# A change to a kernel

A Trainium2 kernel in raw Bass. Each change is traced through the code before it is run; then its result is given, and at the end why.

## The inputs

From the reference program:

~~~python
kernel_name = 'mk_decoder_preln_d2_seqx_r8_04e0b0'
~~~

The reference program's inputs, by name, type and shape:

~~~text
x: float32 [1, 1024, 128]
ctx_768: float32 [1, 6404, 96]
mask_BxS2_bf1: bool [1, 6404]
L0_attn_qkv_w: float32 [384, 128]
L0_attn_q_norm_w: float32 [128]
L0_attn_k_norm_w: float32 [128]
L0_attn_lr_proj_w: float32 [12, 128]
L0_attn_lr_proj_b: float32 [12]
L0_attn_w0: float32 [4, 64, 32]
L0_attn_w1: float32 [4, 32, 64]
L0_attn_w2: float32 [4, 64, 32]
L0_xattn_Wq: float32 [128, 128]
L0_xattn_bq: float32 [128]
L0_xattn_Wk: float32 [96, 128]
L0_xattn_bk: float32 [128]
L0_xattn_Wv: float32 [96, 128]
L0_xattn_bv: float32 [128]
L0_xattn_Wo: float32 [128, 128]
L0_xattn_bo: float32 [128]
L0_ffn_router_w: float32 [160, 128]
L0_ffn_expert_bias: float32 [160]
L0_ffn_w_gate: float32 [160, 64, 128]
L0_ffn_w_down: float32 [160, 128, 64]
L0_ffn_w_gate_shared: float32 [64, 128]
L0_ffn_w_down_shared: float32 [128, 64]
L1_attn_in_proj_w: float32 [128, 512]
L1_attn_conv_w: float32 [256, 4]
L1_attn_conv_b: float32 [256]
L1_attn_x_proj_w: float32 [256, 40]
L1_attn_dt_proj_w: float32 [8, 256]
L1_attn_dt_proj_b: float32 [256]
L1_attn_A_log: float32 [256, 16]
L1_attn_D: float32 [256]
L1_attn_out_proj_w: float32 [256, 128]
L1_attn_ln_g: float32 [128]
L1_attn_ln_b: float32 [128]
L1_xattn_g_norm: float32 [128]
L1_xattn_Wq: float32 [128, 512]
L1_xattn_Wkv: float32 [96, 1024]
L1_xattn_null_kv: float32 [2, 64]
L1_xattn_q_scale: float32 [64]
L1_xattn_k_scale: float32 [64]
L1_xattn_Wo: float32 [512, 128]
L1_xattn_g_out: float32 [128]
L1_ffn_router_gate: float32 [8, 128]
L1_ffn_w_gate: float32 [8, 512, 128]
L1_ffn_router_up: float32 [8, 128]
L1_ffn_w_up: float32 [8, 512, 128]
L1_ffn_router_down: float32 [8, 512]
L1_ffn_w_down: float32 [8, 128, 512]
~~~

## The kernel

This version passes the check below. Parts that the changes do not touch are left out, as marked.

~~~python
import numpy as np
import concourse.bass as bass
from concourse import mybir
from contextlib import ExitStack
P = 128
TOKENS = 1024
TILES = TOKENS // P
D = 128
F32 = mybir.dt.float32
BF16 = mybir.dt.bfloat16
FP16 = mybir.dt.float16
U8 = mybir.dt.uint8
# ... lines 13 to 18 left out
        self.engine, self.semaphore, self.count, self.turn = engine, semaphore, 0, 0
# ... lines 20 to 51 left out
CHUNKS = TOKENS // CHUNK
# ... lines 53 to 77 left out
def opening_stage(nc, k, d):
    with ExitStack() as ctx:
        sb = lambda name, shape, dt=F32: ctx.enter_context(nc.sbuf_tensor("a_" + name, shape, dt))
        ps = lambda name, shape: ctx.enter_context(nc.psum_tensor("a_" + name, shape, F32))
        sem = lambda name: k.semaphore("a_" + name)
# ... lines 83 to 110 left out
        xn, xnT = sb("xn", [P, TILES, D]), sb("xnT", [P, TOKENS])
# ... lines 112 to 120 left out
        qT, kT, vT = sb("qT", [P, TOKENS]), sb("kT", [P, TOKENS]), sb("vT", [P, TOKENS])
# ... lines 122 to 127 left out
        A, bA, M = sb("A", [P, 3, P]), sb("bA", [P, 3, P]), sb("M", [P, 3, P])
# ... lines 129 to 132 left out
        B = [ps(f"b{i}", [P, 512]) for i in range(4)]
# ... lines 134 to 139 left out
        summed, rooted, scaled, kn_done, nulled, lo_done, k0_split, split = [
            sem(n) for n in ("summed", "rooted", "scaled", "kn_done", "nulled", "lo_done", "k0_split", "split")]
# ... lines 142 to 154 left out
        s_A, s_Asb, s_A2, s_M, s_XTp, s_Xp = sem("A"), sem("Asb"), sem("A2"), sem("M"), sem("XTp"), sem("Xp")
# ... lines 156 to 164 left out
        with nc.Block() as block:
# ... lines 166 to 208 left out
            def _(e):
# ... lines 210 to 216 left out
                def context():
                    e.wait_ge(null_sum, 1)
                    finish(G.tensor_tensor(nroot[:], nsum[:], mhalf[:, 0:8], ALU.pow), null_root)
                    for tick in range(TICKS):
# ... lines 221 to 223 left out
                        if 0 <= t < KVT:
                            part = lambda i: k0_parts[t // 2 % 2][:, i, P * (t % 2):P * (t % 2) + P]
                            e.wait_ge(k0_done, t + 1)
                            finish(G.tensor_tensor(kr[:], kf[:], part(0), ALU.subtract), split)
                            finish(G.tensor_tensor(part(1), kr[:], zeros[:, 0:P], ALU.add), split)
                            finish(G.tensor_tensor(kf[:], kr[:], part(1), ALU.subtract), split)
# ... lines 230 to 272 left out
            def _(e):
                ACTIVATE = nc.scalar.activation
                def context():
# ... lines 276 to 278 left out
                    for tick in range(TICKS):
                        t = tick - 3
                        if 0 <= t < KVT:
                            e.wait_ge(k1_tr, t + 1)
                            need(e, st_k1[t // 2 % 2], 16 * (t // 4))
                            ACTIVATE(k1_parts[t // 2 % 2][:, 0, :, P * (t % 2):P * (t % 2) + P], psT[:], ACT.Copy)\
# ... lines 285 to 287 left out
                        if 0 <= t < KVT:
# ... lines 289 to 296 left out
                            ACTIVATE(v0_out[s][:, j, :].rearrange("p (h f) -> p h f", f=32)[:, :, 0:16],
                                     psV[:, P:2 * P].rearrange("p (h f) -> p h f", f=16), ACT.Copy).then_inc(v0_done, 1)
# ... lines 299 to 305 left out
                        if t < KVT:
# ... lines 307 to 309 left out
                            ACTIVATE(v1_out[s][:, j, :], psV[:], ACT.Copy, scale=mask[:, t:t + 1]).then_inc(v1_done, 1)
# ... lines 311 to 313 left out
                for j in range(2):
                    e.wait_ge(s_tr, j + 1)
                    ACTIVATE(xnT[:, 512 * j:512 * j + 512], B[j][:], ACT.Copy).then_inc(s_xT, 1)
                fill("xn")
                for t in range(TILES):
                    e.wait_ge(s_proj, t + 1)
                    ACTIVATE(qkv[:, t, :], B[(t + 2) % 4][:, 0:396], ACT.Copy).then_inc(s_evac, 1)
# ... lines 321 to 338 left out
                for j in range(6):
                    e.wait_ge(s_tr3, j + 1)
                    dst = (qT, kT, vT)[j // 2]
                    ACTIVATE(dst[:, 512 * (j % 2):512 * (j % 2) + 512], B[j % 4][:], ACT.Copy).then_inc(s_T3, 1)
# ... lines 343 to 348 left out
                for c in range(UPDATES):
# ... lines 350 to 353 left out
                    ACTIVATE(hbm[:], B[1][:], ACT.Copy).then_inc(s_sig, 1)
# ... lines 355 to 358 left out
                    for h in range(NH):
                        r0, r1 = DH * h, DH * h + DH
                        ins = ACTIVATE(grad[r0:r1, 2, :], B[1][r0:r1, DHID * h:DHID * h + DHID], ACT.Copy)
# ... lines 362 to 365 left out
                    for r in range(ROUNDS):
# ... lines 367 to 372 left out
                        ACTIVATE(X[:], B[1][:, 0:192].rearrange("p (a b) -> p a b", a=3), ACT.Copy).then_inc(s_Xs, 1)
# ... lines 374 to 769 left out
HALF = TOKENS // 2
TILES_IN_TURN = 4
def banks_in_turn(n):
    bank = [i % 3 if i < n - 1 or i % 3 else 1 for i in range(n)]
# ... lines 774 to 777 left out
def xattn0_stage(nc, k, d):
    with ExitStack() as ctx:
        sb = lambda name, shape, dt=F32: ctx.enter_context(nc.sbuf_tensor("x_" + name, shape, dt))
        ps = lambda name, shape: ctx.enter_context(nc.psum_tensor("x_" + name, shape, F32))
        sem = lambda name: k.semaphore("x_" + name)
# ... lines 783 to 792 left out
        xn, xnT = sb("xn", [P, TILES, D]), sb("xnT", [P, TOKENS])
        qf, qr = sb("qf", [P, TOKENS]), sb("qr", [P, TOKENS])
        q_parts = sb("q_parts", [P, 3, TOKENS], BF16)
# ... lines 796 to 821 left out
        o_copied, s_mm, s_copied, inverted, on_done, y_mm, y_done = [
            sem(n) for n in ("o_copied", "s_mm", "s_copied", "inverted", "on_done", "y_mm", "y_done")]
# ... lines 824 to 853 left out
        with nc.Block() as block:
# ... lines 855 to 904 left out
            def _(e):
# ... lines 906 to 912 left out
                for u in range(UNITS):
                    e.wait_ge(inverted, 4 * (u + 1))
                    if u:
                        e.wait_ge(y_mm, u)
                    nc.gpsimd.tensor_tensor(on[:], o_sb[:], recip[:], ALU.mult).then_inc(on_done, 1)
            @block.scalar
            def _(e):
                for j in range(2):
                    e.wait_ge(s_tr, j + 1)
                    nc.scalar.activation(xnT[:, 512 * j:512 * j + 512], psE[:, j, :], ACT.Copy).then_inc(s_xT, 1)
# ... lines 923 to 927 left out
                def put_maxima_in_rows(u, entry):
# ... lines 929 to 931 left out
                    nc.scalar.activation(mrow[:], psM[2 * entry % 3][0:48, 0:P], ACT.Copy).then_inc(m_row, 1)
                def copy_output(u):
# ... lines 934 to 936 left out
                    nc.scalar.activation(o_sb[:], psO[:], ACT.Copy).then_inc(o_copied, 1)
                def copy_sums(u, entry):
# ... lines 939 to 941 left out
                    nc.scalar.activation(sums[:], psM[2 * entry % 3][:], ACT.Copy).then_inc(s_copied, 1)
                for n in range(3 * EARLY):
# ... lines 944 to 946 left out
                    nc.scalar.activation(copied[:, n % 2, :, :], psE[:, 2 * (n % 2):2 * (n % 2) + 2, 0:CHUNK0],
                                         ACT.Copy).then_inc(pre_copied, 1)
# ... lines 949 to 972 left out
            def _(e):
# ... lines 974 to 1028 left out
                def project(u, entry):
# ... lines 1030 to 1034 left out
                    ins.then_inc(y_mm, 1)
# ... lines 1036 to 1082 left out
            def _(e):
# ... lines 1084 to 1140 left out
                def pass_on(semaphore, count, entry):
# ... lines 1142 to 1144 left out
                    e.sem_inc(max_done, 2)
                def add_output(u, entry):
                    e.wait_ge(y_mm, u + 1)
# ... lines 1148 to 1188 left out
PAIRS_IN_TURN = 4
ITEM_SLOTS = 4
def moe0_stage(nc, k, d):
    with ExitStack() as ctx:
        sb = lambda name, shape, dt=F32: ctx.enter_context(nc.sbuf_tensor("f_" + name, shape, dt))
        sem = lambda name: k.semaphore("f_" + name)
        B = [ctx.enter_context(nc.psum_tensor(f"f_b{i}", [P, 512], F32)) for i in range(8)]
# ... lines 1196 to 1200 left out
        xn, xnT = sb("xn", [P, TILES, D]), sb("xnT", [P, TOKENS])
# ... lines 1202 to 1205 left out
        combT = sb("combT", [P, 2, TOKENS])
        spread = sb("spread", [P, PAIRS_IN_TURN, TOKENS])
# ... lines 1208 to 1212 left out
        outT = sb("outT", [P, TOKENS])
# ... lines 1214 to 1217 left out
        s_comb, c_tr, c_copied, r_copied, c_stored = [sem(n) for n in ("comb", "c_tr", "c_copied", "r_copied", "c_stored")]
# ... lines 1219 to 1223 left out
        out_mm, out_copied, out_tr, added = sem("out_mm"), sem("out_copied"), sem("out_tr"), sem("added")
# ... lines 1225 to 1232 left out
        with nc.Block() as block:
            @block.sync
            def _(sp):
# ... lines 1236 to 1240 left out
                for h in range(2):
                    cols = slice(512 * h, 512 * h + 512)
                    sp.wait_ge(c_copied, h + 1)
# ... lines 1244 to 1247 left out
                def spread_rows(s, pair):
                    for e in range(2):
                        sp.dma_start(spread[INTER0 * e:INTER0 * e + INTER0, s, :],
                                     d.comb_dram[bass.ds(pair * 2 + e, 1), :].to_broadcast([INTER0, TOKENS]))\
# ... lines 1252 to 1268 left out
            def _(e):
                e.sem_inc(silu_done, SILU0)
                for j in range(2):
                    e.wait_ge(s_tr, j + 1)
                    nc.scalar.activation(xnT[:, 512 * j:512 * j + 512], B[j][:], ACT.Copy).then_inc(s_xT, 1)
# ... lines 1274 to 1278 left out
                for h in range(2):
                    e.wait_ge(c_tr, 2 * h + 1)
                    nc.scalar.activation(combT[:, 0, 512 * h:512 * h + 512], B[6 + h][:], ACT.Copy).then_inc(c_copied, 1)
# ... lines 1282 to 1288 left out
                for h in range(2):
                    e.wait_ge(out_mm, 1)
                    nc.scalar.activation(outT[:, 512 * h:512 * h + 512], out_ps[h][:], ACT.Copy)\
                        .then_inc(out_copied, 1)
            @block.tensor
            def _(e):
# ... lines 1295 to 1342 left out
                ins.then_inc(out_mm, 1)
# ... lines 1344 to 1348 left out
            def _(e):
                V = nc.vector
                step = Steps(e, dve)
                e.sem_inc(hidden_done, HID0)
                e.sem_inc(down_mm, DOWN0)
                norm_statistics(nc, step, x, stats, moments, 1e-5, var[:]).then_inc(to_pow, 1)
                e.wait_ge(from_pow, 1)
                norm_apply(nc, x, moments, rstd, xn).then_inc(s_xn, 1)
                e.wait_ge(load, 16 * LOADS)
                for t in range(TILES):
                    e.wait_ge(s_logits, t + 1)
                    ins = V.tensor_tensor(logits[:, t, :], B[t][:, 0:EXPERTS], bias[:], ALU.add)
                ins.then_inc(s_biased, 1)
                e.wait_ge(s_probs, 1)
                for t in range(TILES):
                    ins = V.max(top[:, t, :], probs[:, t, :])
                step(ins)
                for t in range(TILES):
                    ins = V.match_replace(rest[:, t, :], top[:, t, :], probs[:, t, :], -1.0)
                step(ins)
                step(V.tensor_reduce(tsum[:], top[:], AX.X, ALU.add))
                step(V.tensor_scalar(tsum[:], tsum[:], 1e-9, None, ALU.add))
                step(V.reciprocal(tscale[:], tsum[:]))
                step(V.tensor_scalar(tscale[:], tscale[:], SCALE0, None, ALU.mult))
                for h in range(2):
                    rows = slice(4 * h, 4 * h + 4)
                    step(V.scalar_tensor_tensor(comb[:, rows, :], rest[:, rows, :], 0.0, probs[:, rows, :],
                                                ALU.is_lt, ALU.mult))
                    V.tensor_tensor(comb[:, rows, :], comb[:, rows, :],
                                    tscale[:, rows].unsqueeze(2).to_broadcast([P, 4, EXPERTS]), ALU.mult)\
                        .then_inc(s_comb, 1)
                for h in range(2):
                    e.wait_ge(c_tr, 2 * h + 2)
                    V.tensor_copy(combT[0:EXPERTS - P, 1, 512 * h:512 * h + 512], B[2 + h][0:EXPERTS - P, :])\
                        .then_inc(r_copied, 1)
                def body(c, n, last):
                    for i in range(ITEMS):
                        if i % 2 == 0:
                            e.wait_ge(c_loaded[i // 2], c * 32 + 32)
                        e.wait_ge(silu_done, n + (i + 1 + SILU0))
                        e.wait_ge(down_mm, n + (i + 1 - ITEM_SLOTS + DOWN0))
                        V.tensor_tensor(hidden[:, i % ITEM_SLOTS, :], act_out[:, i % ITEM_SLOTS, :],
                                        spread[:, i // 2, 512 * (i % 2):512 * (i % 2) + 512], ALU.mult)\
                            .then_inc(hidden_done, 1)
                turns(e, body)
                e.wait_ge(out_tr, 1)
                for j in range(2):
                    xs = x[:, 4 * j:4 * j + 4, :].rearrange("p t f -> p (t f)")
                    V.tensor_tensor(xs, xs, B[6 + j][:], ALU.add).then_inc(added, 1)
                e.wait_ge(added, 2)
DIN, STATES, DT_RANK, TAPS = 256, 16, 8, 4
CH = DIN // P
PROJ = DT_RANK + 2 * STATES
def mamba_stage(nc, k, d):
    with ExitStack() as ctx:
        sb = lambda name, shape, dt=F32: ctx.enter_context(nc.sbuf_tensor("ssm_" + name, shape, dt))
        sem = lambda name: k.semaphore("ssm_" + name)
        B = [ctx.enter_context(nc.psum_tensor(f"m_b{i}", [P, TOKENS], F32)) for i in range(4)]
        x, ident = k.x, k.ident
        in_proj, out_proj = sb("in_proj", [P, 2 * DIN]), sb("out_proj", [P, CH, D])
        in_scaled, in_bias = sb("in_scaled", [P, 2 * DIN]), sb("in_bias", [P, 4])
        conv_w, conv_b = sb("conv_w", [P, CH, TAPS]), sb("conv_b", [P, CH])
        x_proj, dt_proj, dt_b = sb("x_proj", [P, CH, PROJ]), sb("dt_proj", [DT_RANK, DIN]), sb("dt_b", [P, CH])
        a_log, skip = sb("a_log", [P, CH, STATES]), sb("skip", [P, CH])
        ln_g, ln_b = sb("ln_g", [P, 1]), sb("ln_b", [P, 1])
        sel = sb("sel", [3 * PROJ, 2 * STATES * P], BF16)
        stats, moments = sb("stats", [P, TILES, 6]), sb("moments", [P, TILES, 2])
        var, rstd, mhalf = sb("var", [P, TILES]), sb("rstd", [P, 2, TILES]), k.mhalf
        ratio, scale = sb("ratio", [P, TILES]), sb("scale", [P, TILES])
        xl, xn, xnT = sb("xl", [P, TILES, D]), sb("xn", [P, TILES, D]), sb("xnT", [P, TOKENS])
        upad = sb("upad", [P, CH, TOKENS + TAPS - 1])
        conv = [sb(f"conv{i}", [P, CH, TOKENS]) for i in range(2)]
        u, zs = sb("u", [P, CH, TOKENS]), sb("zs", [P, CH, TOKENS])
        dbc = sb("dbc", [DT_RANK, TOKENS])
        neg_ident = sb("neg_ident", [PROJ, PROJ], BF16)
        dbc_parts = sb("dbc_parts", [PROJ, 3, TOKENS], BF16)
        stack = sb("stack", [3 * PROJ, TOKENS], BF16)
        z, en, eu, et = sb("z", [P, CH, TOKENS]), sb("en", [P, CH, TOKENS]), sb("eu", [P, CH, TOKENS]), sb("et", [P, CH, TOKENS])
        delta, du = sb("delta", [P, CH, TOKENS]), sb("du", [P, CH, TOKENS])
        a = sb("a", [P, CH, STATES])
        a_neg = sb("a_neg", [P, CH * STATES])
# ... lines 1430 to 1438 stand in the diff
        with nc.Block() as block:
            @block.sync
            def _(sp):
                column = lambda v: v.rearrange("(f o) -> f o", o=1)
                for dst, src in ((in_proj[:], d.m_in_proj), (ln_g[:], column(d.m_ln_g)), (ln_b[:], column(d.m_ln_b))):
                    sp.dma_start(dst, src).then_inc(S["load_in"], 16)
                for dst, src in ((conv_w[:], d.m_conv_w), (conv_b[:], d.m_conv_b), (a_log[:], d.m_a_log),
                                 (x_proj[:], d.m_x_proj), (dt_proj[:], d.m_dt_proj), (dt_b[:], d.m_dt_b),
                                 (skip[:], d.m_d), (out_proj[:], d.m_out_proj)):
                    sp.dma_start(dst, src).then_inc(S["load"], 16)
                sp.dma_start(sel[:], d.m_sel).then_inc(S["load_sel"], 16)
                for part in range(3):
                    sp.wait_ge(S["split"], part + 1)
                    sp.dma_start(stack[PROJ * part:PROJ * part + PROJ, :], dbc_parts[:, part, :]).then_inc(S["stacked"], 16)
                sp.wait_ge(S["stacked"], 48)
            @block.gpsimd
            def _(e):
                for n in range(2):
                    e.wait_ge(S["to_pow"], n + 1)
                    nc.gpsimd.tensor_tensor(rstd[:, n, :], (var, ratio)[n][:], mhalf[:], ALU.pow)\
                        .then_inc(S["from_pow"], 1)
                e.wait_ge(S["from_pow"], 2)
# ... lines 1461 to 1468 stand in the diff
                                .then_inc(S["was_read"], 1)
            @block.scalar
            def _(e):
                A = nc.scalar.activation
                e.wait_ge(S["load"], 16 * LOADS)
                A(a[:], a_log[:], ACT.Exp).then_inc(S["a_exp"], 1)
                for h in range(2):
                    e.wait_ge(S["tr"], h + 1)
                    cols = slice(512 * h, 512 * h + 512)
                    A(xnT[:, cols], B[0][:, cols], ACT.Copy).then_inc(S["xT"], 1)
                e.wait_ge(S["biased"], 1)
                for j in range(CH):
                    e.wait_ge(S["xz"], j + 1)
                    A(upad[:, j, TAPS - 1:], B[1 + j][:], ACT.Identity, bias=in_bias[:, j:j + 1]).then_inc(S["copied"], 1)
                for j in range(CH):
                    e.wait_ge(S["xz"], 3 + j)
                    A(zs[:, j, :], B[3 if j == 0 else 0][:], ACT.Silu, bias=in_bias[:, 2 + j:3 + j]).then_inc(S["copied"], 1)
                for j in range(CH):
                    e.wait_ge(S["conv_done"], j + 1)
                    A(u[:, j, :], conv[1][:, j, :], ACT.Silu).then_inc(S["silu_done"], 1)
                e.wait_ge(S["dbc_mm"], 1)
                A(dbc[:], B[0][0:DT_RANK, :], ACT.Copy).then_inc(S["dbc_done"], 1)
                for j in range(CH):
                    e.wait_ge(S["dt_mm"], j + 1)
                    A(z[:, j, :], B[1 + j][:], ACT.Identity, bias=dt_b[:, j:j + 1]).then_inc(S["z_done"], 1)
                for j in range(CH):
                    e.wait_ge(S["neg"], j + 1)
                    A(en[:, j, :], et[:, j, :], ACT.Exp).then_inc(S["exped"], 1)
                for j in range(CH):
                    e.wait_ge(S["one"], j + 1)
                    A(delta[:, j, :], eu[:, j, :], ACT.Ln).then_inc(S["lned"], 1)
                for j in range(CH):
                    e.wait_ge(S["lned"], j + 1)
# ... lines 1502 to 1509 stand in the diff
                              scale=a_neg[:, bass.ds(2 * m + (s + STATES * j), 1)]).then_inc(S["decayed"], 1)
                        e.wait_ge(S["c_mm"], 2 * m + (s + 1))
                        e.wait_ge(S["was_read"], 4 * m + (2 * s - 2 + READ0))
                        A(c_rows[:, s, :], B[0][:], ACT.Copy).then_inc(S["c_copied"], 1)
            @block.tensor
            def _(e):
                T = nc.tensor
                e.wait_ge(S["load_in"], 16 * LOADS_IN)
                for c in range(4):
                    ins = T.matmul(B[3][:, c:c + 1], in_proj[:, P * c:P * c + P], ln_b[:], start=True, stop=True)
                ins.then_inc(S["bias_mm"], 1)
                for h in range(2):
                    e.wait_ge(S["xn"], h + 1)
                    for t in range(4 * h, 4 * h + 4):
                        ins = T.transpose(B[0][:, P * t:P * t + P], xn[:, t, :], ident[:])
                    ins.then_inc(S["tr"], 1)
                e.wait_ge(S["scaled_in"], 1)
                e.wait_ge(S["biased"], 1)
                for c, bank in enumerate((1, 2, 3, 0)):
                    for h in range(2):
                        if c == 0:
                            e.wait_ge(S["xT"], h + 1)
                        ins = T.matmul(B[bank][:, 512 * h:512 * h + 512], in_scaled[:, P * c:P * c + P],
                                       xnT[:, 512 * h:512 * h + 512], start=True, stop=True)
                    ins.then_inc(S["xz"], 1)
                e.wait_ge(S["load"], 16 * LOADS)
                for j in range(CH):
                    e.wait_ge(S["silu_done"], j + 1)
                    for h in range(2):
                        ins = T.matmul(B[0][0:PROJ, 512 * h:512 * h + 512], x_proj[:, j, :],
                                       u[:, j, 512 * h:512 * h + 512], start=(j == 0), stop=False, skip_group_check=True)
                ins.then_inc(S["dbc_mm"], 1)
                e.wait_ge(S["dbc_done"], 1)
                for j in range(CH):
                    for h in range(2):
                        ins = T.matmul(B[1 + j][:, 512 * h:512 * h + 512], dt_proj[:, P * j:P * j + P],
                                       dbc[:, 512 * h:512 * h + 512], start=True, stop=True)
                    ins.then_inc(S["dt_mm"], 1)
                for part in range(2):
                    e.wait_ge(S["split"], part + 1)
                    for h in range(2):
                        ins = T.matmul(B[0][0:PROJ, 512 * h:512 * h + 512], neg_ident[:],
                                       dbc_parts[:, part, 512 * h:512 * h + 512], start=False, stop=(part == 1),
                                       skip_group_check=True)
                    ins.then_inc(S["reduced"], 1)
                e.wait_ge(S["stacked"], 48)
                e.wait_ge(S["load_sel"], 16)
                e.wait_ge(S["split"], 3)
                e.wait_ge(S["z_done"], CH)
                def spread(bank, row):
                    for h in range(2):
                        ins = T.matmul(B[bank][:, 512 * h:512 * h + 512], sel[:, bass.ds(row * P, P)],
                                       stack[:, 512 * h:512 * h + 512], start=True, stop=True)
                    return ins
                def add_reads(n, s, first=False, last=False):
                    for j in range(CH):
                        e.wait_ge(S["was_read"], 2 * n + (j + 1 + READ0))
                        for h in range(2):
                            ins = T.matmul(B[2 + j][:, 512 * h:512 * h + 512], ident[:],
# ... lines 1569 to 1593 stand in the diff
                    e.wait_ge(S["gated"], h + 1)
                    for t in range(4 * h, 4 * h + 4):
                        for j in range(CH):
                            ins = T.matmul(B[0][:, P * t:P * t + P], conv[1][:, j, P * t:P * t + P], out_proj[:, j, :],
                                           start=(j == 0), stop=(j == CH - 1))
                    ins.then_inc(S["out_mm"], 1)
            @block.vector
# ... lines 1601 to 1607 stand in the diff
                e.wait_ge(S["load_in"], 16 * LOADS_IN)
                V.tensor_scalar(in_scaled[:], in_proj[:], ln_g[:], None, ALU.mult).then_inc(S["scaled_in"], 1)
                e.wait_ge(S["from_pow"], 1)
                step(V.tensor_tensor(ratio[:], moments[:, :, 1], rstd[:, 0, :], ALU.mult))
                step(V.tensor_tensor(ratio[:], ratio[:], rstd[:, 0, :], ALU.mult))
                step(V.tensor_scalar(ratio[:], ratio[:], 1e-5, None, ALU.add))
                e.sem_inc(S["to_pow"], 1)
                e.wait_ge(S["bias_mm"], 1)
                V.tensor_copy(in_bias[:], B[3][:, 0:4]).then_inc(S["biased"], 1)
                e.wait_ge(S["from_pow"], 2)
                step(V.tensor_tensor(scale[:], rstd[:, 0, :], rstd[:, 1, :], ALU.mult))
                for t in range(TILES):
                    ins = V.tensor_scalar(xn[:, t, :], x[:, t, :], moments[:, t, 0:1], scale[:, t:t + 1],
                                          ALU.subtract, ALU.mult)
                    if t % 4 == 3:
                        ins.then_inc(S["xn"], 1)
                step(norm_apply(nc, x, moments, rstd[:, 0, :], xl))
                step(V.tensor_tensor(x[:], x[:], xl[:], ALU.add))
                e.wait_ge(S["a_exp"], 1)
                step(V.tensor_scalar(a_neg[:], a[:].rearrange("p c n -> p (c n)"), -1.0, None, ALU.mult))
                e.wait_ge(S["consts"], 1)
                for j in range(CH):
                    e.wait_ge(S["copied"], j + 1)
                    for tap in range(TAPS):
                        src = upad[:, j, tap:tap + TOKENS]
                        if tap == 0:
                            ins = V.tensor_scalar(conv[0][:, j, :], src, conv_w[:, j, 0:1], conv_b[:, j:j + 1],
                                                  ALU.mult, ALU.add)
                        else:
                            ins = V.scalar_tensor_tensor(conv[tap % 2][:, j, :], src, conv_w[:, j, tap:tap + 1],
                                                         conv[(tap + 1) % 2][:, j, :], ALU.mult, ALU.add)
                        if tap < TAPS - 1:
                            step(ins)
                    ins.then_inc(S["conv_done"], 1)
                def split_rows(part):
                    if part:
                        e.wait_ge(S["reduced"], part)
                    V.tensor_copy(dbc_parts[:, part, :], B[0][0:PROJ, :]).then_inc(S["split"], 1)
                e.wait_ge(S["dbc_done"], 1)
                split_rows(0)
                split_rows(1)
                for j in range(CH):
                    e.wait_ge(S["z_done"], j + 1)
                    V.scalar_tensor_tensor(et[:, j, :], z[:, j, :], -1.0, z[:, j, :], ALU.mult, ALU.min)\
                        .then_inc(S["neg"], 1)
                split_rows(2)
                for j in range(CH):
                    e.wait_ge(S["exped"], j + 1)
                    V.tensor_scalar(eu[:, j, :], en[:, j, :], 1.0, None, ALU.add).then_inc(S["one"], 1)
                for j in range(CH):
                    e.wait_ge(S["one"], j + 1)
                    V.scalar_tensor_tensor(et[:, j, :], eu[:, j, :], -1.0, en[:, j, :], ALU.add, ALU.subtract)\
                        .then_inc(S["a_done"], 1)
                for j in range(CH):
                    e.wait_ge(S["lned"], j + 1)
                    V.scalar_tensor_tensor(z[:, j, :], z[:, j, :], 0.0, delta[:, j, :], ALU.max, ALU.add)\
                        .then_inc(S["a_done"], 1)
                for j in range(CH):
                    e.wait_ge(S["inved"], j + 1)
                    e.wait_ge(S["a_done"], CH + j + 1)
                    step(V.tensor_tensor(et[:, j, :], et[:, j, :], du[:, j, :], ALU.mult))
                    V.tensor_tensor(delta[:, j, :], z[:, j, :], et[:, j, :], ALU.subtract).then_inc(S["soft"], 1)
                    e.wait_ge(S["soft"], j + 1)
                    ins = V.tensor_tensor(du[:, j, :], delta[:, j, :], u[:, j, :], ALU.mult)
                    step(ins)
                with e.Fori(0, STATES // 2) as m:
# ... lines 1674 to 1685 stand in the diff
                    ins = V.scalar_tensor_tensor(conv[0][:, j, :], u[:, j, :], skip[:, j:j + 1], B[2 + j][:],
                                                 ALU.mult, ALU.add)
                step(ins)
                for h in range(2):
                    cols = slice(512 * h, 512 * h + 512)
                    V.tensor_tensor(conv[1][:, :, cols], conv[0][:, :, cols], zs[:, :, cols], ALU.mult)\
                        .then_inc(S["gated"], 1)
                for h in range(2):
                    e.wait_ge(S["out_mm"], h + 1)
                    xs = x[:, 4 * h:4 * h + 4, :].rearrange("p t f -> p (t f)")
                    V.tensor_tensor(xs, xs, B[0][:, 512 * h:512 * h + 512], ALU.add).then_inc(S["added"], 1)
                e.wait_ge(S["added"], 2)
HEADS1, DH1 = 8, 64
INNER1 = HEADS1 * DH1
SCALE1 = 8.0
MASKED = -1e4
M_PARTS = 2
MAX_BANKS1 = banks_in_turn(8)
def stable_norm(nc, step, x, out, top, stats, moments, var, rstd, to_pow, wait_pow):
    V = nc.vector
    step(V.tensor_reduce(top[:, 0, :], x[:], AX.X, ALU.max))
    step(V.reciprocal(top[:, 1, :], top[:, 0, :]))
    step(V.tensor_tensor(out[:], x[:], top[:, 1, :].unsqueeze(2).to_broadcast([P, TILES, D]), ALU.mult))
    norm_statistics(nc, step, out, stats, moments, 1e-5, var[:]).then_inc(to_pow, 1)
    wait_pow()
    step(norm_apply(nc, out, moments, rstd, out))
CHUNK0, CHUNKS0 = 496, 13
TILES0 = 51
LOADS_IN_UNIT = 26
QS_ROWS = ((0, 0), (16, 1), (32, 0), (48, 0), (64, 2), (96, 1))
QM_PARTS = (0, 1, 0)
LOWEST = -3e38
def xattn1_stage(nc, k, d):
    with ExitStack() as ctx:
        sb = lambda name, shape, dt=F32: ctx.enter_context(nc.sbuf_tensor("y_" + name, shape, dt))
        ps = lambda name, shape: ctx.enter_context(nc.psum_tensor("y_" + name, shape, F32))
        sem = lambda name: k.semaphore("y_" + name)
        x, ident = k.x, k.ident
        ROWS2 = DH1 + M_PARTS
        ks1 = sb("ks1", [P, 2, 2 * KVP], FP16)
        ks2 = sb("ks2", [ROWS2, 2, 2 * KVP], FP16)
        ks1_by_head, ks2_by_head = [t[:].rearrange("p s (j n) -> p s j n", j=2) for t in (ks1, ks2)]
        qa = sb("qa", [P, 8, 2, HALF], FP16)
        qb = sb("qb", [ROWS2, 8, 2, HALF], FP16)
        probs = sb("probs", [P, TILES_IN_TURN, 2 * 512])
        q_sb = probs[:].rearrange("p a (b f) -> p (a b) f", b=2)
        qsq = ks1[:, 1, 8 * TOKENS:8 * TOKENS + 4 * INNER1].bitcast(F32).rearrange("p (s f) -> p s f", s=2)
        q_parts = ks1[:, 1, 0:8 * TOKENS].rearrange("p (a g n) -> p a g n", a=2, g=4)
        wq, wo = sb("wq", [P, INNER1]), sb("wo", [P, 4, D])
        qscale, kscale, g_norm = sb("qscale", [P, 1]), sb("kscale", [P, 1]), sb("g_norm", [P, 1])
        g_out = sb("g_out", [P, D])
        mask_u8, mask_bias = sb("mask_u8", [P, KVT], U8), sb("mask_bias", [P, KVT])
        stats, moments = sb("stats", [P, TILES, 6]), sb("moments", [P, TILES, 2])
        var, rstd, mhalf = sb("var", [P, TILES]), sb("rstd", [P, TILES]), k.mhalf
        top, scale = sb("top", [P, TILES]), sb("scale", [P, TILES])
        xn, xnT = sb("xn", [P, TILES, D]), sb("xnT", [P, TOKENS])
        qsum, qroot = sb("qsum", [P, 64]), sb("qroot", [P, 64])
        acc = sb("acc", [P, 2, 2 * 512])
        values = sb("values", [P, TILES_IN_TURN, P])
        zero, ones = sb("zero", [P, 512], BF16), sb("ones", [P, DH1])
        maxima = sb("maxima", [P, 2, 2, 4, KEY_TURNS])
        running = sb("running", [P, 2, 2, 2, 512], BF16)
        copied = sb("copied", [P, 2, 2 * 512], BF16)
        mneg, mres = sb("mneg", [P, 8]), sb("mres", [P, 8])
        mpart, mpf = sb("mpart", [P, M_PARTS, 8], FP16), sb("mpf", [P, M_PARTS, 8])
        mrow = sb("mrow", [8 * M_PARTS, P], FP16)
        o_sb, recip = xnT[:, 0:512], xnT[:, 512:1024]
        ysum = sb("ysum", [P, TILES, D])
        psE = ps("E", [P, 4, 512])
        psO_pair = ps("O", [P, 2, 512])
        psO = [psO_pair[:, i, :] for i in range(2)]
        psM = ps("M", [P, 2, 512])
        names = ("load consts dve to_pow from_pow xn tr xT wq_done q_mm squared summed rooted q_done q_tr hi_done "
                 "lo_done q_first q_rest ones_in scored exped pv max_mm max_done spare_mm spare_copied merged "
                 "summed_v m_ready m_tr m_row m_placed "
                 "o_mm o_copied s_mm inverted on_done y_mm y_done").split()
        S = {n: sem(n) for n in names}
        k_loaded = [sem(f"k_loaded{s}") for s in range(2)]
        v_loaded = [sem(f"v_loaded{s}") for s in range(2)]
        LOADS = 9
# ... lines 1766 to 1771 left out
        def turns(engine, body, first, last):
            for c in range(first):
                body(c)
            with engine.Fori(first, KEY_TURNS - last) as c:
# ... lines 1776 to 1790 left out
        with nc.Block() as block:
# ... lines 1792 to 1858 left out
            def _(e):
                A = nc.scalar.activation
                A(qroot[:, 0:1], ident[:, 0:1], ACT.Sqrt).then_inc(S["rooted"], 1)
                for j in range(2):
                    e.wait_ge(S["tr"], j + 1)
                    A(xnT[:, 512 * j:512 * j + 512], psE[:, j, :], ACT.Copy).then_inc(S["xT"], 1)
                for t in range(TILES):
                    e.wait_ge(S["q_mm"], t + 1)
                    A(q_sb[:, t, :], psE[:, (t + 2) % 4, :], ACT.Copy)
# ... lines 1868 to 1873 left out
                for g in range(4):
                    e.wait_ge(S["q_tr"], g + 1)
                    A(q_parts[:, 0, g, :], psE[:, 2 * (g % 2):2 * (g % 2) + 2, :].rearrange("p a b -> p (a b)"),
                      ACT.Copy, scale=qscale[:, 0:1]).then_inc(S["hi_done"], 1)
                def put_maxima_in_rows(u):
# ... lines 1879 to 1881 left out
                    A(mrow[:], psO[u % 2][0:8 * M_PARTS, 0:P], ACT.Copy).then_inc(S["m_row"], 1)
                def copy_spare(u, c, g, scores=psM[:]):
# ... lines 1884 to 1893 left out
                    A(out, scores, ACT.Copy).then_inc(S["spare_copied"], 1)
                early = lambda g: psE[:, 2 * g:2 * g + 2, :]
                e.sem_inc(S["spare_copied"], SPARE0)
# ... lines 1897 to 1907 left out
                for u in range(UNITS):
# ... lines 1909 to 1924 left out
                    def copy_output(u):
                        e.wait_ge(S["o_mm"], u + 1)
                        if u:
                            e.wait_ge(S["y_mm"], u)
                        A(o_sb, psO[u % 2], ACT.Copy).then_inc(S["o_copied"], 1)
# ... lines 1930 to 1932 left out
            def _(e):
# ... lines 1934 to 1964 left out
                def first(u, c, g):
# ... lines 1966 to 1973 left out
                def late_first(u, c, g):
                    if u < UNITS:
                        e.wait_ge(S["spare_copied"], number(u, c, g) + SPARE0)
                        first(u, c, g)
# ... lines 1978 to 2018 left out
                def project(u):
# ... lines 2020 to 2023 left out
                    ins.then_inc(S["y_mm"], 1)
# ... lines 2025 to 2030 left out
                first(1, 0, 0)
# ... lines 2032 to 2034 left out
                first(1, 0, 1)
                for c in range(1, LEAD):
                    for g in range(2):
                        first(1, c, g)
# ... lines 2039 to 2076 left out
            def _(e):
                V = nc.vector
                step = Steps(e, S["dve"])
                for name, start in (("pv", PV0), ("max_done", MAX0), ("summed_v", SUM0), ("merged", MERGED0)):
                    e.sem_inc(S[name], start)
# ... lines 2082 to 2169 left out
                def add_output(u):
                    e.wait_ge(S["y_mm"], u + 1)
# ... lines 2172 to 2262 left out
def moe1_stage(nc, k, d):
    with ExitStack() as ctx:
        sb = lambda name, shape, dt=F32: ctx.enter_context(nc.sbuf_tensor("g_" + name, shape, dt))
        sem = lambda name: k.semaphore("g_" + name)
        B = [ctx.enter_context(nc.psum_tensor(f"g_b{i}", [P, 512], F32)) for i in range(8)]
# ... lines 2268 to 2274 left out
        xn, xnT = sb("xn", [P, TILES, D]), sb("xnT", [P, TOKENS])
# ... lines 2276 to 2289 left out
        names = ("load w_in_loaded w_down_loaded dve to_pow from_pow xn tr xT_all logits_mm logits_sb diffed exped combined x_slot in_mm "
                 "mixed g_done silu_done inter_done i_tr iT rd_mm rd_sb down_mm ddiff dexp y_done").split()
        S = {n: sem(n) for n in names}
        LOADS = 3
        MIX0, Y0, IN0 = 4, 1, 1
# ... lines 2295 to 2313 left out
        with nc.Block() as block:
# ... lines 2315 to 2325 left out
            def _(e):
                A = nc.scalar.activation
                for j in range(2):
                    e.wait_ge(S["tr"], j + 1)
                    A(xnT[:, 512 * j:512 * j + 512], B[j][:], ACT.Copy).then_inc(S["xT_all"], 1)
                e.wait_ge(S["logits_mm"], 1)
                A(logits[:].rearrange("p a b -> p (a b)"), B[2][:, 0:2 * TILES * E1], ACT.Copy).then_inc(S["logits_sb"], 1)
# ... lines 2333 to 2336 left out
                def copy_tokens(t):
                    e.wait_ge(S["in_mm"], t * ITEMS + IN0)
                    A(xT[:], xnT[:, bass.ds(t * P, P)], ACT.Copy).then_inc(S["x_slot"], 1)
                def body(t, first, last):
                    if not last:
                        copy_tokens(t)
                    if not first:
# ... lines 2344 to 2346 left out
                        A(interT[:].rearrange("p c t -> p (c t)"), B[4][:], ACT.Copy).then_inc(S["iT"], 1)
# ... lines 2348 to 2354 left out
            def _(e):
                T = nc.tensor
                e.sem_inc(S["in_mm"], IN0)
# ... lines 2358 to 2376 left out
                def down(t, g):
                    if g == 0:
                        e.wait_ge(S["y_done"], t - 1 + Y0)
# ... lines 2380 to 2383 left out
                def body(t, first, last):
# ... lines 2385 to 2387 left out
                    if not first:
# ... lines 2389 to 2394 left out
                    if not first:
# ... lines 2396 to 2403 left out
                    if not first:
# ... lines 2405 to 2412 left out
            def _(e):
                V = nc.vector
                step = Steps(e, S["dve"])
                e.sem_inc(S["mixed"], MIX0)
                e.sem_inc(S["y_done"], Y0)
# ... lines 2418 to 2438 left out
                def body(t, first, last):
                    if not last:
                        mix(t, range(0, 2))
                    if not first:
# ... lines 2443 to 2448 left out
                    if not first:
# ... lines 2450 to 2456 left out
                    if not first:
                        e.wait_ge(S["down_mm"], t)
                        xt = x[:].rearrange("p t f -> p (t f)")[:, bass.ds((t - 1) * D, D)]
                        for ex in range(E1):
# ... lines 2461 to 2466 left out
                            else:
                                ins.then_inc(S["y_done"], 1)
                                e.wait_ge(S["y_done"], t + Y0)
# ... lines 2470 to 2510 left out
def layout(w):
# ... lines 2512 to 2559 left out
    sel = np.zeros((3, PROJ, 2 * STATES, P), f32)
    for n in range(2 * STATES):
        sel[:, DT_RANK + n, n] = 1
    a["m_sel"] = sel.reshape(3 * PROJ, 2 * STATES * P).astype(bf16)
# ... lines 2564 to 2574 left out
def kernel(**inputs):
# ... lines 2576 to 2582 left out
    for name, shape, dt in (("k0_dram", (P, 3, KVP), BF16), ("v0_dram", (P, KVT, 256), F32),
                            ("v1_dram", (P, KVT, 512), F32), ("k1_dram", (P, 2, 4, KVP), FP16),
                            ("q0_dram", (P, 3, TOKENS), BF16), ("comb_dram", (EXPERTS, TOKENS), F32)):
        vars(d)[name] = nc.dram_tensor(name, shape, dt, kind="Internal").ap()
    d.out = nc.dram_tensor("out", (1, TOKENS, D), F32, kind="ExternalOutput").ap()
# ... lines 2588 to 2590 left out
~~~

## The check

Each version is built for the chip and then run in the instruction-level simulator with its race detector on. The run must end, and the outputs must be finite and agree with the reference within bounds. A version can fail by a data race, a semaphore race, a deadlock, NaN or inf, wrong values, a read of memory that it has not written, or a refusal by the build. The simulator fills memory that was never written with NaN and refuses most reads of bytes that still belong to an earlier tile.

## Change 1, to the kernel above

~~~diff
--- before.py
+++ after.py
@@ -1430,9 +1430,10 @@
         drive = sb("drive", [P, CH, TOKENS])
         state, read = sb("state", [P, 2, CH, TOKENS]), sb("read", [P, 2, CH, TOKENS])
         c_rows = sb("c_rows", [P, 2, TOKENS])
+        b_rows, pool_drive = sb("b_rows", [P, TOKENS]), sb("pool_drive", [P, TOKENS])
         names = ("load load_in load_sel consts dve to_pow from_pow scaled_in bias_mm biased xn tr xT xz copied conv_done "
                  "silu_done dbc_mm dbc_done reduced split stacked dt_mm z_done neg exped one lned inved soft driver a_exp "
-                 "a_done b_mm c_mm c_copied decayed driven scanned was_read y_mm y_all gated out_mm added").split()
+                 "a_done b_copied pool_driven b_mm c_mm c_copied decayed driven scanned was_read y_mm y_all gated out_mm added").split()
         S = {n: sem(n) for n in names}
         LOADS_IN, LOADS = 3, 8
         DRIVEN0, READ0, Y0, SCAN0, C0 = 2, 4, 4, 2, 1
@@ -1461,8 +1462,13 @@
                 nc.gpsimd.memset(upad[:, :, 0:TAPS - 1], 0.0).then_inc(S["consts"], 1)
                 with e.Fori(0, STATES // 2) as m:
                     for s in range(2):
-                        e.wait_ge(S["c_copied"], 2 * m + (s + 1 + C0))
                         for j in range(CH):
+                            if (s, j) == (0, 1):
+                                e.wait_ge(S["b_copied"], m + 1)
+                                e.wait_ge(S["scanned"], 4 * m + SCAN0)
+                                nc.gpsimd.tensor_tensor(pool_drive[:], du[:, 1, :], b_rows[:], ALU.mult)\
+                                    .then_inc(S["pool_driven"], 1)
+                            e.wait_ge(S["c_copied"], 2 * m + (s + 1 + C0))
                             e.wait_ge(S["scanned"], 4 * m + (2 * s + j + 1 + SCAN0))
                             e.wait_ge(S["y_mm"], 4 * m + (2 * s + j - 3 + Y0))
                             nc.gpsimd.tensor_tensor(read[:, s, j, :], state[:, s, j, :], c_rows[:, s, :], ALU.mult)\
@@ -1502,8 +1508,13 @@
                     A(du[:, j, :], delta[:, j, :], ACT.Exp, scale=-1.0).then_inc(S["inved"], 1)
                 e.wait_ge(S["soft"], CH)
                 e.sem_inc(S["c_copied"], C0)
+                e.sem_inc(S["pool_driven"], DRIVEN0)
                 with e.Fori(0, STATES // 2) as m:
                     for s in range(2):
+                        if s == 1:
+                            e.wait_ge(S["b_mm"], 2 * m + 2)
+                            e.wait_ge(S["pool_driven"], m + DRIVEN0)
+                            A(b_rows[:], B[0][:], ACT.Copy).then_inc(S["b_copied"], 1)
                         for j in range(CH):
                             e.wait_ge(S["scanned"], 4 * m + (2 * s + j + SCAN0))
                             A(B[1][:], delta[:, j, :], ACT.Exp,
@@ -1569,25 +1580,27 @@
                                            read[:, s, j, 512 * h:512 * h + 512], start=first, stop=last,
                                            skip_group_check=True)
                         ins.then_inc(S["y_all"] if last else S["y_mm"], 1)
-                def spread_c(n):
-                    e.wait_ge(S["driven"], 2 * n + (2 + DRIVEN0))
-                    spread(0, n + STATES).then_inc(S["c_mm"], 1)
+                def spread_c(m, s):
+                    e.wait_ge(S["driven"], 3 * m + (2 + s))
+                    if s:
+                        e.wait_ge(S["b_copied"], m + 1)
+                    spread(0, 2 * m + (s + STATES)).then_inc(S["c_mm"], 1)
                 def spread_b(n):
                     e.wait_ge(S["c_copied"], n + C0)
                     spread(0, n).then_inc(S["b_mm"], 1)
-                def next_state(n, s, first=False):
-                    spread_c(n + 1)
-                    spread_b(n + 2)
-                    add_reads(n, s, first)
+                def next_state(m, s, first=False):
+                    spread_c(m if s == 0 else m + 1, 1 - s)
+                    spread_b(2 * m + (s + 2))
+                    add_reads(2 * m + s, s, first)
                 spread(0, 0).then_inc(S["b_mm"], 1)
-                spread_c(0)
+                spread_c(0, 0)
                 spread_b(1)
                 next_state(0, 0, first=True)
-                next_state(1, 1)
+                next_state(0, 1)
                 with e.Fori(1, STATES // 2 - 1) as m:
                     for s in range(2):
-                        next_state(2 * m + s, s)
-                spread_c(STATES - 1)
+                        next_state(m, s)
+                spread_c(STATES // 2 - 1, 1)
                 add_reads(STATES - 2, 0)
                 add_reads(STATES - 1, 1, last=True)
                 for h in range(2):
@@ -1601,7 +1614,7 @@
             def _(e):
                 V = nc.vector
                 step = Steps(e, S["dve"])
-                for name, start in (("driven", DRIVEN0), ("was_read", READ0), ("y_mm", Y0), ("scanned", SCAN0)):
+                for name, start in (("was_read", READ0), ("y_mm", Y0), ("scanned", SCAN0)):
                     e.sem_inc(S[name], start)
                 norm_statistics(nc, step, x, stats, moments, 1e-5, var[:]).then_inc(S["to_pow"], 1)
                 V.tensor_scalar(neg_ident[:], ident[0:PROJ, 0:PROJ], -1.0, None, ALU.mult)
@@ -1674,12 +1687,18 @@
                     for s in range(2):
                         e.wait_ge(S["b_mm"], 2 * m + (s + 1))
                         for j in range(CH):
+                            source = pool_drive[:] if (s, j) == (1, 1) else drive[:, j, :]
                             e.wait_ge(S["scanned"], 4 * m + (2 * s + j - 1 + SCAN0))
-                            V.tensor_tensor(drive[:, j, :], du[:, j, :], B[0][:], ALU.mult).then_inc(S["driven"], 1)
-                            e.wait_ge(S["driven"], 4 * m + (2 * s + j + 1 + DRIVEN0))
+                            if (s, j) == (1, 1):
+                                e.wait_ge(S["pool_driven"], m + (1 + DRIVEN0))
+                            else:
+                                if s:
+                                    e.wait_ge(S["b_copied"], m + 1)
+                                V.tensor_tensor(source, du[:, j, :], B[0][:], ALU.mult).then_inc(S["driven"], 1)
+                                e.wait_ge(S["driven"], 3 * m + (2 * s + j + 1))
                             e.wait_ge(S["decayed"], 4 * m + (2 * s + j + 1))
                             e.wait_ge(S["was_read"], 4 * m + (2 * s + j - 3 + READ0))
-                            V.tensor_tensor_scan(state[:, s, j, :], B[1][:], drive[:, j, :], 0.0, ALU.mult,
+                            V.tensor_tensor_scan(state[:, s, j, :], B[1][:], source, 0.0, ALU.mult,
                                                  ALU.add).then_inc(S["scanned"], 1)
                 for j in range(CH):
                     e.wait_ge(S["y_all"], j + 1)
~~~

### Trace

1. The diff, in order.
 - Buffers: adds `b_rows` and `pool_drive`, each `[P, TOKENS]` fp32, 4096 B per partition, and semaphores `b_copied` and `pool_driven`.
 - Pool: between its reads (0,0) and (0,1) of each trip it writes `pool_drive` from `du[:, 1, :]` and `b_rows`. The `c_copied` wait moves inside the `j` loop.
 - ACT: adds 2 to `pool_driven`. At s=1 it copies B[0] into `b_rows`.
 - PE: `spread_c(m, s)` waits on a new `driven` count, and on `b_copied` for s=1. The callers are re-indexed.
 - DVE: `driven` no longer starts at 2. Drive (1,1) is gone and its scan reads `pool_drive`. Drive (1,0) waits on `b_copied`.

2. Space. Parameters and small tiles come to about 7 KB and `sel` to 8192 B. `xl`, `xn` and `xnT` take 12288; `upad` 8216; `conv`, `u` and `zs` 32768; `dbc`, `neg_ident`, `dbc_parts` and `stack` 12368. `z` to `et` take 32768, `delta` and `du` 16384, `drive` 8192, `state` and `read` 32768, `c_rows` 8192. With the new 8192 the stage holds about 188 KB (187,672 B), and `k.x`, `ident` and `mhalf` add about 4.6 KB. The Trainium skill's SBUF page gives about 208 KiB (212,992 B) usable, so about 20 KB remains for the unseen parts of `k`. How `k.semaphore` allocates is left out; two more names are a small growth.

3. Does the new `driven` count match? DVE increments at (0,0), (0,1) and (1,0), three per trip. Its own waits `3 * m + (2 * s + j + 1)` give 1, 2, 3 at m=0; 10, 11, 12 at m=3; 22, 23, 24 at m=7. Each equals the count just after its own drive. `spread_c(m, 0)` waits for 3m+2, which means both s=0 reads of B[0] are over. `spread_c(m, 1)` waits for 3m+3, the (1,0) read. No other engine increments `driven`, so no foreign increment can meet these waits.

4. Who still reads B[0] when PE overwrites it? At s=1 the readers are DVE (1,0) and the ACT copy. PE waits `driven` 3m+3 and `e.wait_ge(S["b_copied"], m + 1)`, covering both. `spread_b(n)` waits `c_copied` at n+1. C copies bring that semaphore to k+2 after copy k, so copy n-1 has finished reading.

5. Can ACT and DVE read B[0] together? The Trainium skill's PSUM page makes two engines reading one bank and quadrant a collision. The b copy waits `b_mm` 2m+2, and that spread followed C copy 2m, itself behind `driven` 3m+2, so DVE's s=0 reads are over. DVE's (1,0) read waits `b_copied` m+1, after the ACT copy. The C(2m+1) copy waits `c_mm`, behind `driven` 3m+3. The next DVE read waits `b_mm` 2m+3, behind C copy 2m+1. Each pair is separated.

6. `b_rows` reuse: ACT waits `pool_driven` at m+2. The initial amount is 2 and Pool adds one per trip, so m Pool multiplies are complete: 2 at m=0, 5 at m=3, 9 at m=7. The `sem_inc` precedes ACT's own waits, and Pool's first increment comes after `b_copied`, thus after it too. DVE needs m+3, reachable only with Pool's increment of trip m. No ambiguous increment is found.

7. `pool_drive` reuse: the previous reader is scan index 4m-1. Pool waits `scanned` 4m+2, and 4m completed scans give exactly 4m+2. At m=0 the starting 2 meets it and there is no earlier reader. The write-to-read order is `e.wait_ge(S["pool_driven"], m + (1 + DRIVEN0))` before the scan with source `pool_drive[:]`.

8. Is `du[:, 1, :]` final when Pool first reads it? The `scanned` starting value proves nothing here. The chain is DVE `step(ins)` on `du`, then its drives, `driven` 2, PE `c_mm` 1, ACT `c_copied` 2, PE `b_mm` 2, ACT `b_copied` 1, Pool. Each link is a completion semaphore, so the write is ordered. Pool's operands are all SBUF fp32 on the same partitions. Its neighbouring instructions write `read` and share no written bytes with it.

9. `drive` slots: slot 0 is used at (0,0) and (1,0), slot 1 only at (0,1). The `scanned` wait with i-1 finished scans covers scan i-2 and all earlier ones, so dropping one use of slot 1 only lengthens its gap. The scan has one PSUM and one SBUF tensor input, as before.

10. Deadlock, m=0. PE spreads b0. ACT decays (0,0). DVE drives (0,0), scans, ACT decays (0,1), DVE drives and scans it; `driven` is 2. PE writes c0, ACT copies it, `c_copied` is 2, PE writes b1. Pool does read (0,0). ACT copies b1 to `b_rows`. Pool multiplies; DVE drives (1,0) once ACT has copied. ACT's decay (1,0) needs two scans, already done. DVE scans (1,0); PE writes c1 at `driven` 3. ACT decays (1,1), then copies c1, needing no Pool read. DVE scans (1,1) after the multiply. PE writes b2, then adds reads 0 and 1. Nothing in the chain loops.

11. Middle trip m. Could Pool be stuck before its multiply? Read (0,0) has index 4m and needs `y_mm` 4m+1, meaning PE's add of read 4m-4. That lies in `next_state(m-1, 0)`, before the spreads of c(2m) and b(2m+1). Those adds need reads up to 4m-3, which Pool issued before. Read (1,0) needs the add of 4m-2 in `next_state(m-1, 1)`, behind spread b(2m+1), which needs only C copy 2m. C copy 2m+1 waits `was_read` 4m+4, that is 4m reads done, all from earlier trips. Scan (1,1) waits for reads through 4m-1 and the multiply, which needs neither that scan nor c(2m+1). The order is acyclic.

12. Last trip and indices. The PE loop runs m=1..6; its end issues `spread_c(7, 0)`, `spread_b(15)` and the adds of state 13. `spread_c(7, 1)` then waits `driven` 24 and `b_copied` 8, both reached. Rows: 2·7+1+16=31, inside the 32 blocks of `sel`. The prologue `next_state(0, 1)` issues c(2) through `spread_c(1, 0)` at `driven` 5, then b(3). Every row from 0 to 15 and 16 to 31 is spread once, in alternation.

13. Values: `b_rows` holds b(2m+1) and multiplies `du` of j=1, which is what the removed drive computed. The moved `c_copied` wait still precedes every `read` write.

14. Weighing: no fault was found. The riskiest access is ACT's new read of B[0] beside DVE's (1,0) read and PE's next spread. It is closed by `e.wait_ge(S["b_copied"], m + 1)` on both DVE and PE. The residue is the unseen semaphore allocation. The forecast is a pass.

Verdict before the run: it passes the check (chance of passing: 91 in 100).

### Result

The version passed the check. It also gave the right result on a Trainium2 chip.

## Why change 1 passed

A near version failed with a data race:

~~~text
PsumBankConflict: PSUM bank conflict (core 0): DVE READ(m_b0) and the earlier Activation READ(m_b0) both use PSUM bank 0, partitions 0-31, and nothing orders them: the earlier instruction is Activation instruction #1070 and engine DVE is only synchronized with Activation instructions through #1069.
Prior Instruction I-12424 : ACT Activation wait:S[ssm_pool_driven]>=R[Activation_tmp_12421] out=[dt.float32@ssm_b_rows_set:[[1024, 128], [1, 1024]]] in=[dt.float32@m_b0_set:[[1024, 128], [1, 1024]], 0, 1, 0] func=ActivationFunctionType.Copy  update:S[ssm_b_copied]++1
[cut]
~~~

From that version to this one:

~~~diff
--- before.py
+++ after.py
@@ -1693,4 +1693,6 @@
                                 e.wait_ge(S["pool_driven"], m + (1 + DRIVEN0))
                             else:
+                                if s:
+                                    e.wait_ge(S["b_copied"], m + 1)
                                 V.tensor_tensor(source, du[:, j, :], B[0][:], ALU.mult).then_inc(S["driven"], 1)
                                 e.wait_ge(S["driven"], 3 * m + (2 * s + j + 1))
~~~

The easiest place to break was `B[0]`, a tensor of two PSUM banks, in the second half of each trip. `b_mm` at 2m+2 releases two readers at once: ACT's `A(b_rows[:], B[0][:], ACT.Copy)` and DVE's drive (1,0). The rule is the Trainium skill's PSUM page: two engines may not access one bank and quadrant at the same time, reads against reads included. DVE's `e.wait_ge(S["b_copied"], m + 1)` makes it start after the copy has finished.

The near version lacks just that wait, and its message names this pair: `DVE READ(m_b0)` against the Activation read that writes `b_rows` and increments `ssm_b_copied`. DVE was synchronized with Activation only through #1069, one short of the copy, #1070.

The other neighbours are ordered too. ACT's copy follows `b_mm` 2m+2, which comes after C copy 2m and so after `driven` 3m+2, when both s=0 drives have read the bank. PE overwrites b(2m+1) only after `driven` 3m+3 and `b_copied` m+1. The C(2m+1) copy follows that spread, and DVE's next read waits for `b_mm` 2m+3, behind that copy.

The trace in hindsight. The forecast was right. Step 5 decided it: it asked whether ACT and DVE can read `B[0]` together and closed the pair with `b_copied`, and step 14 ranked that access as the riskiest. The near version's message confirms that pair.

The recount gives 187,672 B in step 2, DVE `driven` waits of 1 to 3, 10 to 12 and 22 to 24, and a last row of 31.

Step 2 left open the unseen parts of `k`, and steps 2 and 14 how `k.semaphore` allocates; the passing build settles both for this version. The chip run gave the right result.

To carry over. When a change gives a PSUM bank a second reader on another engine, check for a completion wait between the two reads as well as before the next overwrite, since one producer semaphore can release both readers together.
